# A change to a kernel

A Trainium2 kernel in raw Bass. Each change is traced through the code before it is run; then its result is given, and at the end why.

## The inputs

From the reference program:

~~~python
kernel_name = 'mk_flamingo_gated_d2_seqx_r8_2fed6c'
~~~

The reference program's inputs, by name, type and shape:

~~~text
x: float32 [8, 128, 256]
ctx_2048: float32 [8, 128, 256]
g_xattn: float32 [2]
g_ffn: float32 [2]
L0_xattn_ssm_kernel: float32 [16, 256]
L0_xattn_D: float32 [16]
L0_ffn_w_gate: float32 [256, 8]
L0_ffn_w_gate_up: float32 [8, 256, 256]
L0_ffn_w_down: float32 [8, 128, 256]
L0_ffn_w_sh_gate_up: float32 [256, 1024]
L0_ffn_w_sh_down: float32 [512, 256]
L1_ffn_w_router: float32 [256, 32]
L1_ffn_corr_bias: float32 [32]
L1_ffn_gate_w: float32 [32, 256, 176]
L1_ffn_up_w: float32 [32, 256, 176]
L1_ffn_down_w: float32 [32, 176, 256]
L1_ffn_sh_gate_w: float32 [256, 352]
L1_ffn_sh_up_w: float32 [256, 352]
L1_ffn_sh_down_w: float32 [352, 256]
~~~

## The kernel

This version passes the check below. Parts that the changes do not touch are left out, as marked.

~~~python
from contextlib import ExitStack
import numpy as np
import concourse.bass as bass
from concourse import mybir
from concourse.alu_op_type import AluOpType as ALU
F32 = mybir.dt.float32
F32R = mybir.dt.float32r
BF16 = mybir.dt.bfloat16
U32 = mybir.dt.uint32
ACT = mybir.ActivationFunctionType
AX = mybir.AxisListType
P = 128
B, S, D = 8, 128, 256
T = B * S
KT = D // P
HALF = 512
NHALF = T // HALF
HB = HALF // S
A_HEADS, A_HD = 16, 8
C_HEADS, C_HD = 16, 16
# ... lines 21 to 26 stand in the diff
LOWEST = -3.0e38
EXPERTS = [8, 32]
TOPK = [2, 6]
GROUPS, GSIZE, TOPG = 8, 4, 4
HID = [128, 176]
SHARED = [4, 3]
# ... lines 33 to 35 left out
GU = 2 * KT * P
WCOLS = GU + D
def build(nc, a, out):
    with ExitStack() as ctx:
        def sb(name, shape, dt=F32):
            return ctx.enter_context(nc.sbuf_tensor(name, shape, dt))
        def sem(name):
            return ctx.enter_context(nc.semaphore(name))
        X = sb("X", [P, B, D])
        xh = sb("xh", [P, B, D])
        xT_hi = sb("xT_hi", [P, KT, T], F32R)
        xT_lo = sb("xT_lo", [P, KT, T], F32R)
        ident = sb("ident", [P, P])
        ident_bf = sb("ident_bf", [P, P], BF16)
        gates = sb("gates", [P, 4])
        tgates = sb("tgates", [P, 4])
        bnst = sb("bnst", [P, B, 6])
        mv = sb("mv", [P, B, 2])
        rstd = sb("rstd", [P, B])
        nt1 = sb("nt1", [P, B])
        nt2 = sb("nt2", [P, B])
        magic = sb("magic", [P, B], U32)
# ... lines 58 to 70 stand in the diff
        w_lo = [sb(f"w_lo{k}", [P, WCOLS], F32R) for k in range(2)]
        ARENA = 15 * 1024
        arena = sb("arena", [P, ARENA])
        at = [0]
        def take(*shape):
            n = int(np.prod(shape))
            v = arena[:, at[0]:at[0] + n]
            at[0] += n
            assert at[0] <= ARENA, at[0]
            if len(shape) == 1:
                return v
# ... lines 82 to 89 stand in the diff
        oA = take(KT * B, S)
        at[0] = 0
        sg = take(T)
        hh = take(T)
# ... lines 94 to 101 stand in the diff
        gmask = take(B, GROUPS)
        at[0] = 0
        Sm = [take(HQ, S) for _ in range(2)]
        Pm = [[take(HQ, S) for _ in range(NQ)] for _ in range(2)]
        PTs = [take(HQ, S) for _ in range(2)]
        qc = [take(KT, S) for _ in range(2)]
        xr = [take(D) for _ in range(2)]
        mx = [take(HQ) for _ in range(2)]
        oC = take(C_HEADS, C_HD)
# ... lines 111 to 119 stand in the diff
        norm_ready = sem("norm_ready")
# ... lines 121 to 160 stand in the diff
                for t in range(KT):
                    sp.dma_start(KBD[rows, :, t, h, :], a["ctx_T"][t, rows]).then_inc(in_kbd, 16)
            def expert_loads(n):
                q, R = L[n], ROUTED[n]
                def weights(t, k):
                    sp.wait_ge(q["wlo_d"], t + 1)
                    sp.dma_start(w_raw[:, k, :], a[f"w{n}"][t + 2]).then_inc(w_in[n][k], 16)
# ... lines 168 to 178 left out
                if n == 0:
                    sp.dma_start(comb_dram[0], combT[0:EXPERTS[0], :]).then_inc(q["comb_out"], 16)
                else:
                    rep = HID[1] // CHUNK
# ... lines 183 to 192 stand in the diff
                        t = 2 * i + (SHARED[n] + k)
                        weights(t, (SHARED[n] + k) % 2)
                        sp.wait_ge(q["sc_done"], 4 * i + 2 * (k + 1))
# ... lines 196 to 201 left out
            for q in range(B // 2):
                sp.wait_ge(x_new, 8 + q + 1)
                sp.dma_start(out[2 * q:2 * q + 2].rearrange("b s d -> s b d"), X[:, 2 * q:2 * q + 2, :]).then_inc(out_done, 16)
# ... lines 205 to 227 stand in the diff
                    pool.wait_ge(conv_done, h - 1)
                src = kT3[:, :, bass.ds(h * A_HD, A_HD)]
                pool.tensor_tensor(kv[k], src.unsqueeze(3).broadcast_to([P, KT * B, A_HD, A_HD]),
                                   src.unsqueeze(2).broadcast_to([P, KT * B, A_HD, A_HD]), ALU.mult).then_inc(kv_ready, 1)
            pool.wait_ge(in_kT, 16)
            for k in range(2):
                key_value(k, k, True)
# ... lines 235 to 253 stand in the diff
                    act.wait_ge(w_in[n][k], 16 * (t // 2 + 1) if landed is None else landed)
                    if not (isinstance(t, int) and t < 2):
                        act.wait_ge(q["gu_done"], 2 * t - 2)
                    act.copy(w_hi[k][:, :GU], w_raw[:, k, :GU]).then_inc(q["whi_gu"], 1)
                def step(t, k, landed=None, last=False):
                    if not last:
                        split_gu(t + 1, 1 - k, landed)
                    if not (isinstance(t, int) and t < 2):
                        act.wait_ge(q["down_done"], t - 1)
                    act.copy(w_hi[k][:, GU:], w_raw[:, k, GU:]).then_inc(q["whi_d"], 1)
                    for h in range(NHALF):
                        act.wait_ge(q["gu_done"], 2 * t + (h + 1))
                        act.activation(sg[:, h * HALF:(h + 1) * HALF], bank[2 * h], ACT.Silu).then_inc(q["silu_done"], 1)
                    for h in range(NHALF):
# ... lines 268 to 277 stand in the diff
                    act.activation(rt[1][:, :, 0:E], rt[0][:, :, 0:E], ACT.Exp).then_inc(q["router_act"], 1)
                else:
# ... lines 280 to 300 stand in the diff
                act.wait_ge(q_T, b + 1)
                act.copy(qc[k], bank[6][:, 0:D].rearrange("p (t s) -> p t s", t=KT)).then_inc(q_out, 1)
            def exponentials(b, k, j):
                act.wait_ge(sm_ready, NQ * b + (j + 1))
# ... lines 305 to 326 left out
        def _(dve):
            class Chain:
                def __init__(self):
                    self.n = 0
                def add(self, ins):
                    ins.then_inc(dve_step, 1)
                    self.n += 1
                def wait(self):
                    dve.wait_ge(dve_step, self.n)
                def link(self, ins):
                    self.add(ins)
                    self.wait()
            chain = Chain()
            link = chain.link
# ... lines 341 to 426 stand in the diff
                link(dve.tensor_reduce(rs[0], logits, AX.X, ALU.max))
                dve.tensor_tensor(rt[0][:, :, 0:E], logits, over(rs[0], E), ALU.subtract).then_inc(q["router_in"], 1)
            def route0(q):
                E, K = EXPERTS[0], TOPK[0]
                e, p, sel, c = (rt[k][:, :, 0:E] for k in (1, 2, 3, 4))
# ... lines 432 to 435 left out
                top_mask(p, E, K, sel)
                link(dve.tensor_tensor(c, p, sel, ALU.mult))
# ... lines 438 to 446 stand in the diff
                hi2, lo2 = (rt[k].rearrange("p b e -> p (b e)")[:, 0:B * GROUPS * 2] for k in (4, 5))
                chain.add(dve.tensor_tensor(hi2, pair[:, :, 0], pair[:, :, 1], ALU.max))
                chain.add(dve.tensor_tensor(lo2, pair[:, :, 0], pair[:, :, 1], ALU.min))
                chain.wait()
# ... lines 451 to 460 left out
                fill = rt[4].rearrange("p b e -> p (b e)")[:, 0:B * GROUPS]
                gm = gmask.rearrange("p b g -> p (b g)")
                link(dve.tensor_scalar(fill, gm, 1.0, -LOWEST, ALU.subtract, ALU.mult))
# ... lines 464 to 470 stand in the diff
                def split_gu(t, k):
                    dve.wait_ge(q["whi_gu"], t + 1)
                    dve.tensor_tensor(w_lo[k][:, :GU], w_raw[:, k, :GU], w_hi[k][:, :GU].bitcast(F32),
                                      ALU.subtract).then_inc(q["wlo_gu"], 1)
                def step(t, k, r=None, last=False):
# ... lines 476 to 480 left out
                    for h in range(NHALF):
# ... lines 482 to 486 left out
                            dve.tensor_tensor(hh[:, cols], sg[:, cols], bank[2 * h + 1], ALU.mult).then_inc(q["h_done"], 1)
                        else:
                            index, slot, landed = r
                            if h == 0:
                                dve.wait_ge(c_in[n][slot], landed)
                            dve.tensor_tensor(hh[:, cols], sg[:, cols], cb[slot][:, cols], ALU.mult).then_inc(q["sc_done"], 1)
                            dve.wait_ge(q["sc_done"], 2 * index + (h + 1))
                            dve.tensor_tensor(hh[:, cols], hh[:, cols], bank[2 * h + 1], ALU.mult).then_inc(q["h_done"], 1)
                    for h in range(NHALF):
                        cols = slice(h * HALF, (h + 1) * HALF)
# ... lines 497 to 525 stand in the diff
            def less_maximum(b, j, first=False):
                scores = bank[j].rearrange("p (h s) -> p h s", h=HQ)
                dve.wait_ge(s_ready, NQ * b + (j + 1))
                dve.tensor_reduce(mx[j % 2], scores, AX.X, ALU.max).then_inc(mx_ready, 1)
# ... lines 530 to 533 left out
            def add_heads(b):
                o = bank[7][:, 0:C_HEADS * (C_HD + 1)].rearrange("p (h c) -> p h c", h=C_HEADS)
                dve.wait_ge(pv_ready, b + 1)
                dve.reciprocal(rC[0], o[:, :, C_HD]).then_inc(o_out, 1)
                dve.wait_ge(o_out, 4 * b + 1)
                dve.tensor_scalar(rC[1], rC[0], tgates[:, 1:2], None, ALU.mult).then_inc(o_out, 1)
                dve.wait_ge(o_out, 4 * b + 2)
                dve.tensor_tensor(oC, o[:, :, 0:C_HD], over(rC[1], C_HD), ALU.mult).then_inc(o_out, 1)
# ... lines 542 to 561 stand in the diff
                    attend(2 * i + (1 + k), (1 + k) % 2)
# ... lines 563 to 600 stand in the diff
                    for t in range(KT):
                        c = (b % 2) * D + t * P
                        mm = pe.transpose(bank[q][:, c:c + P], oA[:, t * B + b, :], ident[:])
# ... lines 604 to 614 stand in the diff
                        for g in range(2):
                            m = 0
                            for c in range(KT):
                                w = slice((g * KT + c) * P, (g * KT + c + 1) * P)
                                for wp, xp in ((w_hi[k], xT_hi), (w_hi[k], xT_lo), (w_lo[k], xT_hi)):
                                    mm = pe.matmul(bank[2 * h + g], wp[:, w], xp[:, c, x], start=m == 0, stop=m == 3 * KT - 1)
                                    m += 1
                        mm.then_inc(q["gu_done"], 1)
                def down(t, k, first=False, last=False):
                    pe.wait_ge(q["wlo_d"], t + 1)
                    for h in range(NHALF):
                        pe.wait_ge(q["hlo_done"], 2 * t + (h + 1))
                        x = slice(h * HALF, (h + 1) * HALF)
                        for c in range(KT):
                            w = slice(GU + c * P, GU + (c + 1) * P)
# ... lines 630 to 660 stand in the diff
                    for k in range(2):
                        gate_up(2 * i + (S0 + k), (S0 + k) % 2)
                        down(2 * i + (S0 + k - 1), (S0 + k - 1) % 2)
                for t in range(N - 2, N):
                    gate_up(t, t % 2)
# ... lines 666 to 673 stand in the diff
                            mm = pe.transpose(bank[p][:, c:c + P], yT[:, t, b * S:(b + 1) * S], ident[:])
                    mm.then_inc(q["yT_ready"], 1)
            experts(0, 1, 1)
            def queries(b, k):
# ... lines 678 to 680 left out
                for t in range(KT):
                    mm = pe.transpose(bank[6][:, t * S:(t + 1) * S], xr[k][:, t * P:(t + 1) * P], ident[:])
                mm.then_inc(q_T, 1)
            def scores(b, k, j, first=False):
                if j == 0:
                    pe.wait_ge(q_out, b + 1)
                if not first:
                    pe.wait_ge(sm_ready, NQ * b + (j + 1 - NQ))
                t, h = j // (NQ // KT), HQ * (j % (NQ // KT))
# ... lines 690 to 695 stand in the diff
                        scores(b + 1, 1 - k, j)
                    pe.wait_ge(exp_done, NQ * b + (j + 1))
                    if not (first and j < 2):
                        pe.wait_ge(pt_out, NQ * b + (j - 1))
                    for h in range(HQ):
                        mm = pe.transpose(bank[4 + j % 2][:, h * S:(h + 1) * S], Pm[k][j][:, h, :], ident[:])
# ... lines 702 to 717 stand in the diff
            for j in range(NQ):
                scores(0, 0, j, first=True)
            attend(0, 0, first=True)
            with pe.Fori(0, 2) as i:
                for k in range(2):
                    attend(2 * i + (1 + k), (1 + k) % 2)
# ... lines 724 to 729 stand in the diff
    g, u = (w.reshape(KT, P, n, P).transpose(2, 1, 0, 3).reshape(n, P, KT * P) for w in (gate, up))
    return np.concatenate([g, u, down.reshape(n, P, D)], axis=2)
def _flat(w):
    return w.transpose(1, 0, 2).reshape(D, -1)
def _lay_out(i):
    pad = SHARED[1] * P - i["L1_ffn_sh_gate_w"].shape[1]
# ... lines 736 to 738 left out
    ctx_v = np.ones((S, B, C_HEADS, C_HD + 1), np.float32)
    ctx_v[..., :C_HD] = i["ctx_2048"].transpose(1, 0, 2).reshape(S, B, C_HEADS, C_HD)
    return {
        "x": i["x"],
# ... lines 743 to 749 stand in the diff
        "wr1": i["L1_ffn_w_router"].reshape(KT, P, -1).transpose(1, 0, 2),
        "bias1": i["L1_ffn_corr_bias"],
# ... lines 752 to 771 left out
~~~

## The check

Each version is built for the chip and then run in the instruction-level simulator with its race detector on. The run must end, and the outputs must be finite and agree with the reference within bounds. A version can fail by a data race, a semaphore race, a deadlock, NaN or inf, wrong values, a read of memory that it has not written, or a refusal by the build. The simulator fills memory that was never written with NaN and refuses most reads of bytes that still belong to an earlier tile. The race detector takes semaphore waits and drains, with what follows from them, as order. Queue order serves between TensorE's matmuls and transposes, except in the row-tile case below; on another engine it does not order a compute instruction's write after an earlier compute instruction's read, whatever the distance. It also counts as data races, when nothing orders them, two engines on one PSUM bank and 32-partition quadrant, reads included; two matmuls from different row tiles of one tiling mode into one bank and quadrant; and two Pool instructions in which different Q7 cores both read or both write the same 16 partitions, the cores being counted from each operand's start partition. A wait on an engine's compute instruction covers its earlier compute instructions. Most reads of SBUF or PSUM bytes last written under another tensor's name are refused, padding included.

## Change 1, to the kernel above

~~~diff
--- before.py
+++ after.py
@@ -21,6 +21,7 @@
 TH = P // C_HD
 HQ = 4
 NQ = C_HEADS // HQ
+TOEP = 4
 EPS = 1e-5
 RSQRT_MAGIC = 0x5F3759DF
 MASK = -10000.0 * C_HD ** 0.5
@@ -58,13 +59,11 @@
         V = sb("V", [P, B, C_HEADS, C_HD + 1])
         KBD = sb("KBD", [P, B, KT, TH, S])
         cmask = sb("cmask", [P, HQ, S], BF16)
-        anti = sb("anti", [P, D])
-        skipD = sb("skipD", [P, A_HEADS])
+        lag_rows = sb("lag_rows", [A_HEADS, P + D])
+        skip = sb("skip", [A_HEADS, 1])
         w_raw = sb("w_raw", [P, 2, WCOLS])
         bias1 = sb("bias1", [P, EXPERTS[1]])
         wr = [sb(f"wr{n}", [P, KT, EXPERTS[n]]) for n in range(2)]
-        wr_hi = [sb(f"wr_hi{n}", [P, KT, EXPERTS[n]], F32R) for n in range(2)]
-        wr_lo = [sb(f"wr_lo{n}", [P, KT, EXPERTS[n]], F32R) for n in range(2)]
         h_hi = [sb(f"h_hi{k}", [P, T], F32R) for k in range(2)]
         h_lo = [sb(f"h_lo{k}", [P, T], F32R) for k in range(2)]
         w_hi = [sb(f"w_hi{k}", [P, WCOLS], F32R) for k in range(2)]
@@ -82,8 +81,7 @@
             names = "abcd"[:len(shape)]
             return v.rearrange(f"p ({' '.join(names)}) -> p {' '.join(names)}", **dict(zip(names, shape)))
         kT = take(KT, B, S)
-        toep = take(A_HEADS, D)
-        toepD = [take(D) for _ in range(2)]
+        toep = [take(D) for _ in range(TOEP)]
         kv = [take(KT * B, A_HD, A_HD) for _ in range(2)]
         prod = [take(KT * B, A_HD, A_HD) for _ in range(2)]
         qT = take(KT, T)
@@ -94,8 +92,12 @@
         cb = [take(T) for _ in range(2)]
         combT = take(T)
         yT = take(KT, T)
+        xT = take(KT, T)
         rt = [take(B, EXPERTS[1]) for _ in range(8)]
-        scan = [take(B, 16 + EXPERTS[1]) for _ in range(2)]
+        half_words = take(5, B, 16 + EXPERTS[1]).rearrange("p n b e -> p (n b e)").bitcast(BF16)
+        counts = half_words.rearrange("p (n b e) -> p n b e", n=10, b=B)
+        scan = [counts[:, n, :, :] for n in range(2)]
+        ties, picked = counts[:, 2, :, 0:EXPERTS[1]], counts[:, 3, :, 0:EXPERTS[1]]
         top8 = take(B, 8)
         rs = [take(B) for _ in range(3)]
         comb = take(B, EXPERTS[1])
@@ -111,9 +113,11 @@
         rC = [take(C_HEADS) for _ in range(2)]
         psum = ctx.enter_context(nc.psum_tensor("psum", [P, 8, HALF], F32))
         bank = [psum[:, k, :] for k in range(8)]
-        in_x, in_kT, in_V, in_gates, in_small, in_kbd = (sem(n) for n in
-            ("in_x", "in_kT", "in_V", "in_gates", "in_small", "in_kbd"))
-        in_toep = [sem(f"in_toep{k}") for k in range(2)]
+        in_x = [sem(f"in_x{h}") for h in range(NHALF)]
+        in_kT, in_V, in_gates, in_small, in_kbd = (sem(n) for n in
+            ("in_kT", "in_V", "in_gates", "in_small", "in_kbd"))
+        in_lags, lags_ready, lags_out = sem("in_lags"), sem("lags_ready"), sem("lags_out")
+        in_toep = [sem(f"in_toep{k}") for k in range(TOEP)]
         pool_const, pool_kbd0, pool_v1 = sem("pool_const"), sem("pool_kbd0"), sem("pool_v1")
         dve_step = sem("dve_step")
         act_gates = sem("act_gates")
@@ -121,40 +125,46 @@
         xt_ready = sem("xt_ready")
         xt_out = sem("xt_out")
         xlo_ready = sem("xlo_ready")
-        wr_hi_done, wr_lo_done = sem("wr_hi_done"), sem("wr_lo_done")
-        kv_ready, toepD_ready, conv_done, prod_ready, conv_out = (sem(n) for n in
-            ("kv_ready", "toepD_ready", "conv_done", "prod_ready", "conv_out"))
+        kv_ready, conv_done, prod_ready, conv_out = (sem(n) for n in
+            ("kv_ready", "conv_done", "prod_ready", "conv_out"))
         oT_ready = sem("oT_ready")
         x_new = sem("x_new")
         names = ("logits", "logits_kept", "router_in", "router_act", "comb_ready", "comb_T", "comb_copied",
                  "comb_out", "whi_gu", "whi_d", "wlo_gu", "wlo_d", "gu_done", "down_done", "silu_done",
-                 "sc_done", "h_done", "hhi_done", "hlo_done", "y_copied", "yT_ready")
+                 "sc_done", "h_done", "hhi_done", "hlo_done", "y_bank", "y_copied", "yT_ready", "x_full")
         L = [{name: sem(f"{name}{n}") for name in names} for n in range(2)]
         w_in = [[sem(f"w_in{n}_{k}") for k in range(2)] for n in range(2)]
         c_in = [[sem(f"c_in{n}_{k}") for k in range(2)] for n in range(2)]
         (xr_ready, q_T, q_out, s_ready, mx_ready, sm_ready, exp_done, pt_ready, pt_out, pv_ready, o_out) = (
             sem(n) for n in ("xr_ready", "q_T", "q_out", "s_ready", "mx_ready", "sm_ready", "exp_done",
                              "pt_ready", "pt_out", "pv_ready", "o_out"))
+        c_stats = sem("c_stats")
         out_done = sem("out_done")
         comb_dram = [nc.dram_tensor("comb_rows0", (EXPERTS[0], T), F32, kind="Internal").ap(),
                      nc.dram_tensor("comb_rows1", (ROUTED[1] * P // CHUNK, T), F32, kind="Internal").ap()]
+        lag_dram = nc.dram_tensor("lag_rows_dram", (A_HEADS, P + D), F32, kind="Internal").ap()
         def over(ap, *shape):
             return ap.unsqueeze(len(ap.shape)).broadcast_to([*ap.shape, shape[0]])
-        NORMS_AHEAD = [0, B, 2 * B]
+        XBANK = [[2, 3], [5, 6]]
         routed_pairs = [ROUTED[n] // 2 for n in range(2)]
         block = ctx.enter_context(nc.Block())
         @block.sync
         def _(sp):
+            sp.dma_start(lag_rows[:, P:], a["lags"]).then_inc(in_lags, 16)
+            sp.dma_start(skip[:], a["skip"].unsqueeze(1)).then_inc(in_lags, 16)
             sp.dma_start(kT, a["ctx_T_rev"]).then_inc(in_kT, 16)
-            toep_src = a["lags"]
-            def toeplitz(h0, n):
-                return bass.AP(toep_src.tensor, toep_src.offset + h0 * (P + D) + 1, [[1, P], [P + D, n], [1, D]])
-            sp.dma_start(toep[:, 0:2, :], toeplitz(0, 2)).then_inc(in_toep[0], 16)
-            sp.dma_start(X[:], a["x"].rearrange("b s d -> s b d")).then_inc(in_x, 16)
-            sp.dma_start(toep[:, 2:, :], toeplitz(2, A_HEADS - 2)).then_inc(in_toep[1], 16)
-            for k in range(2):
-                sp.dma_start(w_raw[:, k, :], a["w0"][k]).then_inc(w_in[0][k], 16)
-            sp.dma_start(V[:], a["ctx_v"]).then_inc(in_V, 16)
+            sp.wait_ge(lags_ready, 2)
+            sp.dma_start(lag_dram, lag_rows[:]).then_inc(lags_out, 16)
+            sp.wait_ge(lags_out, 16)
+            toeplitz = bass.AP(lag_dram.tensor, lag_dram.offset + 1, [[1, P], [P + D, A_HEADS], [1, D]])
+            def load_toep(h, k):
+                sp.dma_start(toep[k], toeplitz[:, bass.ds(h, 1), :].rearrange("p o l -> p (o l)")).then_inc(in_toep[k], 16)
+            for k in range(TOEP):
+                load_toep(k, k)
+            with sp.Fori(1, A_HEADS // TOEP) as i:
+                for k in range(TOEP):
+                    sp.wait_ge(conv_done, TOEP * i + (k + 1 - TOEP))
+                    load_toep(TOEP * i + k, k)
             sp.wait_ge(pool_kbd0, 1)
             for h in range(TH):
                 rows = slice(h * C_HD, (h + 1) * C_HD)
@@ -183,10 +193,11 @@
                     sp.dma_start(comb_dram[1].rearrange("(e c) t -> e c t", c=rep),
                                  combT[0:EXPERTS[1], :].unsqueeze(1).broadcast_to([EXPERTS[1], rep, T])
                                  ).then_inc(q["comb_out"], 16)
+                weights(2, 0)
                 sp.wait_ge(q["comb_out"], 16)
                 for k in range(2):
                     combine(k, k)
-                for t in range(2, SHARED[n]):
+                for t in range(3, SHARED[n]):
                     weights(t, t % 2)
                 with sp.Fori(0, routed_pairs[n] - 1) as i:
                     for k in range(2):
@@ -205,23 +216,12 @@
             sp.wait_ge(out_done, 16 * (B // 2))
         @block.gpsimd
         def _(pool):
-            pool.memset(ident[:], 0.0).then_inc(pool_const, 1)
-            pool.memset(ident_bf[:], 0.0).then_inc(pool_const, 1)
-            pool.memset(anti[:], 0.0).then_inc(pool_const, 1)
-            pool.memset(cmask[:], 0.0).then_inc(pool_const, 1)
-            pool.wait_ge(pool_const, 4)
-            pool.affine_select(out=anti[:], in_=anti[:], compare_op=ALU.not_equal, fill=1.0,
-                               base=-(P - 1), pattern=[[1, D]], channel_multiplier=1).then_inc(pool_const, 1)
-            for m in (ident, ident_bf):
+            def diagonal(m, n):
+                pool.memset(m[:], 0.0).then_inc(pool_const, 1)
+                pool.wait_ge(pool_const, n)
                 pool.affine_select(out=m[:], in_=m[:], compare_op=ALU.not_equal, fill=1.0,
                                    base=0, pattern=[[-1, P]], channel_multiplier=1).then_inc(pool_const, 1)
-            pool.affine_select(out=cmask[:], in_=cmask[:], compare_op=ALU.is_ge, fill=MASK,
-                               base=0, pattern=[[0, HQ], [-1, S]], channel_multiplier=1).then_inc(pool_const, 1)
-            pool.dma_start(gates[:], a["gates"].unsqueeze(0).broadcast_to([P, 4])).then_inc(in_gates, 16)
-            pool.dma_start(skipD[:], a["skip"].unsqueeze(0).broadcast_to([P, A_HEADS])).then_inc(in_gates, 16)
-            pool.dma_start(bias1[:], a["bias1"].unsqueeze(0).broadcast_to([P, EXPERTS[1]])).then_inc(in_small, 16)
-            for n in range(2):
-                pool.dma_start(wr[n][:], a[f"wr{n}"]).then_inc(in_small, 16)
+            diagonal(ident, 1)
             kT3 = kT.rearrange("p t b s -> p (t b) s")
             def key_value(h, k, first):
                 if not first:
@@ -235,19 +235,31 @@
             with pool.Fori(1, A_HEADS // 2) as i:
                 for k in range(2):
                     key_value(2 * i + k, k, False)
+            diagonal(ident_bf, 3)
+            pool.memset(cmask[:], 0.0).then_inc(pool_const, 1)
+            pool.wait_ge(pool_const, 5)
+            pool.affine_select(out=cmask[:], in_=cmask[:], compare_op=ALU.is_ge, fill=MASK,
+                               base=0, pattern=[[0, HQ], [-1, S]], channel_multiplier=1).then_inc(pool_const, 1)
             pool.memset(KBD[:], 0.0).then_inc(pool_kbd0, 1)
             pool.wait_ge(in_V, 16)
             pool.memset(V[:, :, :, C_HD:], 1.0).then_inc(pool_v1, 1)
         @block.scalar
         def _(act):
-            act.wait_ge(in_gates, 32)
+            for h in range(NHALF):
+                act.dma_start(X[:, h * HB:(h + 1) * HB, :],
+                              a["x"][h * HB:(h + 1) * HB].rearrange("b s d -> s b d")).then_inc(in_x[h], 16)
+            act.dma_start(gates[:], a["gates"].unsqueeze(0).broadcast_to([P, 4])).then_inc(in_gates, 16)
+            for k in range(2):
+                act.dma_start(w_raw[:, k, :], a["w0"][k]).then_inc(w_in[0][k], 16)
+            for n in range(2):
+                act.dma_start(wr[n][:], a[f"wr{n}"]).then_inc(in_small, 16)
+            act.dma_start(bias1[:], a["bias1"].unsqueeze(0).broadcast_to([P, EXPERTS[1]])).then_inc(in_small, 16)
+            act.dma_start(V[:], a["ctx_v"]).then_inc(in_V, 16)
+            act.wait_ge(in_gates, 16)
             act.activation(tgates[:], gates[:], ACT.Tanh).then_inc(act_gates, 1)
             for n, (h, t) in enumerate((h, t) for h in range(2) for t in range(KT)):
                 act.wait_ge(xt_ready, n + 1)
                 act.copy(qT[:, t, h * HALF:(h + 1) * HALF], bank[2 * t + h]).then_inc(xt_out, 1)
-            act.wait_ge(in_small, 48)
-            for n in range(2):
-                act.copy(wr_hi[n][:], wr[n][:]).then_inc(wr_hi_done, 1)
             def experts(n, transposed):
                 q, S0, N = L[n], SHARED[n], NT[n]
                 def split_gu(t, k, landed=None):
@@ -268,10 +280,13 @@
                         cols = slice(h * HALF, (h + 1) * HALF)
                         act.wait_ge(q["h_done"], 2 * t + (h + 1))
                         act.copy(h_hi[k][:, cols], hh[:, cols]).then_inc(q["hhi_done"], 1)
-                for m, (h, t) in enumerate((h, t) for h in range(2) for t in range(KT)):
+                split_gu(0, 0)
+                halves = [(m, h, t) for m, (h, t) in enumerate((h, t) for h in range(NHALF) for t in range(KT))]
+                for m, h, t in halves:
                     act.wait_ge(xt_ready, 4 * transposed + m + 1)
-                    act.copy(xT_hi[:, t, h * HALF:(h + 1) * HALF], bank[2 * t + h]).then_inc(xt_out, 1)
-                split_gu(0, 0)
+                    act.copy(xT_hi[:, t, h * HALF:(h + 1) * HALF], bank[XBANK[h][t]]).then_inc(xt_out, 1)
+                for m, h, t in halves:
+                    act.copy(xT[:, t, h * HALF:(h + 1) * HALF], bank[XBANK[h][t]]).then_inc(q["x_full"], 1)
                 E = EXPERTS[n]
                 if n == 0:
                     act.wait_ge(q["router_in"], 1)
@@ -280,21 +295,21 @@
                     act.wait_ge(q["logits"], 1)
                     act.activation(rt[1][:, :, 0:E], bank[4][:, 0:B * E].rearrange("p (b e) -> p b e", b=B),
                                    ACT.Sigmoid).then_inc(q["logits_kept"], 1)
-                for t in range(2):
+                for t in range(3):
                     step(t, t % 2)
                 for h in range(NHALF):
                     act.wait_ge(q["comb_T"], h + 1)
                     act.copy(combT[0:E, h * HALF:(h + 1) * HALF], bank[h][0:E, :]).then_inc(q["comb_copied"], 1)
-                for t in range(2, S0):
+                for t in range(3, S0):
                     step(t, t % 2)
                 with act.Fori(0, routed_pairs[n] - 1) as i:
                     for k in range(2):
                         step(2 * i + (S0 + k), (S0 + k) % 2, 16 * i + 16 * ((S0 + k + 1) // 2 + 1))
                 step(N - 2, N % 2)
                 step(N - 1, (N - 1) % 2, last=True)
-                for t in range(KT):
-                    for h in range(NHALF):
-                        act.wait_ge(q["down_done"], N)
+                for h in range(NHALF):
+                    for t in range(KT):
+                        act.wait_ge(q["y_bank"], KT * h + t + 1)
                         act.copy(yT[:, t, h * HALF:(h + 1) * HALF], bank[4 + 2 * t + h]).then_inc(q["y_copied"], 1)
             experts(0, 1)
             def queries(b, k):
@@ -341,86 +356,85 @@
             link(dve.memset(magic[:], RSQRT_MAGIC + 1))
             def statistics():
                 for b in range(B):
-                    chain.add(dve.bn_stats(bnst[:, b, :], X[:, b, :]))
-                chain.wait()
-                for b in range(B):
                     chain.add(dve.bn_aggr(mv[:, b, :], bnst[:, b, :]))
                 chain.wait()
                 link(dve.tensor_scalar(nt2[:], mv[:, :, 1], EPS, None, ALU.add))
                 link(dve.tensor_scalar(nt1[:].bitcast(U32), nt2[:].bitcast(U32), 1, 0xFFFFFFFF,
                                        ALU.logical_shift_right, ALU.bitwise_xor))
                 link(dve.tensor_tensor(rstd[:].bitcast(U32), nt1[:].bitcast(U32), magic[:], ALU.add))
-                for _ in range(4):
+                for _ in range(3):
                     link(dve.scalar_tensor_tensor(out=nt1[:], in0=rstd[:], scalar=-0.5, in1=rstd[:], op0=ALU.mult, op1=ALU.mult))
                     link(dve.tensor_tensor(nt1[:], nt1[:], nt2[:], ALU.mult))
                     link(dve.scalar_tensor_tensor(out=rstd[:], in0=nt1[:], scalar=1.5, in1=rstd[:], op0=ALU.add, op1=ALU.mult))
-            def layer_norm():
-                statistics()
-                for b in range(B):
+            def batch_statistics(b):
+                chain.add(dve.bn_stats(bnst[:, b, :], X[:, b, :]))
+            def norm_rows(b0, b1):
+                for b in range(b0, b1):
                     dve.tensor_scalar(xh[:, b, :], X[:, b, :], mv[:, b, 0:1], rstd[:, b:b + 1],
                                       ALU.subtract, ALU.mult).then_inc(norm_ready, 1)
-            def lag_zero(h, k, first):
+            q3 = qT.rearrange("p t (b s) -> p (t b) s", b=B)
+            def weigh(h, k, first=False):
+                dve.wait_ge(conv_done, h + 1)
                 if not first:
-                    dve.wait_ge(conv_done, h - 1)
-                dve.scalar_tensor_tensor(out=toepD[k], in0=anti[:], scalar=skipD[:, bass.ds(h, 1)], in1=toep[:, bass.ds(h, 1), :].rearrange("p o d -> p (o d)"),
-                                         op0=ALU.mult, op1=ALU.add).then_inc(toepD_ready, 1)
-            q3 = qT.rearrange("p t (b s) -> p (t b) s", b=B)
-            def contract(h, k):
-                dve.wait_ge(conv_done, h + 1)
+                    dve.wait_ge(conv_out, h - 1)
                 y = psum[:, 4 + 2 * k:6 + 2 * k, :].rearrange("p t (b j i) -> p (t b) j i", b=B, j=A_HD)
                 q = q3[:, :, bass.ds(h * A_HD, A_HD)].unsqueeze(2).broadcast_to([P, KT * B, A_HD, A_HD])
                 dve.tensor_tensor(prod[k], y, q, ALU.mult).then_inc(prod_ready, 1)
+            def reduce(h, k):
                 dve.wait_ge(prod_ready, h + 1)
                 dve.tensor_reduce(oA[:, :, bass.ds(h * A_HD, A_HD)], prod[k], AX.X, ALU.add).then_inc(conv_out, 1)
-            dve.wait_ge(in_toep[0], 16)
-            dve.wait_ge(in_gates, 32)
-            dve.wait_ge(pool_const, 8)
+            dve.memset(lag_rows[:, 0:P], 0.0).then_inc(lags_ready, 1)
+            dve.wait_ge(in_lags, 32)
+            dve.tensor_tensor(lag_rows[:, P:P + 1], lag_rows[:, P:P + 1], skip[:], ALU.add).then_inc(lags_ready, 1)
+            for b in range(B):
+                if b % HB == 0:
+                    dve.wait_ge(in_x[b // HB], 16)
+                batch_statistics(b)
+            chain.wait()
+            statistics()
+            norm_rows(0, B)
+            dve.wait_ge(xt_out, 4)
             for k in range(2):
-                lag_zero(k, k, True)
-            dve.wait_ge(in_x, 16)
-            layer_norm()
-            dve.wait_ge(in_toep[1], 16)
-            dve.wait_ge(xt_out, 4)
+                weigh(k, k, first=True)
+            reduce(0, 0)
             with dve.Fori(0, A_HEADS // 2 - 1) as i:
                 for k in range(2):
-                    contract(2 * i + k, k)
-                    lag_zero(2 * i + (k + 2), k, False)
-            for k in range(2):
-                contract(A_HEADS - 2 + k, k)
-            dve.wait_ge(act_gates, 1)
-            def add_banks(ready, gate):
+                    weigh(2 * i + (2 + k), k)
+                    reduce(2 * i + (1 + k), 1 - k)
+            reduce(A_HEADS - 1, 1)
+            def add_banks(ready, gate, before):
                 for q in range(B // 2):
                     dve.wait_ge(ready, q + 1)
-                    dve.scalar_tensor_tensor(out=X[:, 2 * q:2 * q + 2, :].rearrange("p b d -> p (b d)"), in0=bank[q],
-                                             scalar=tgates[:, gate:gate + 1],
-                                             in1=X[:, 2 * q:2 * q + 2, :].rearrange("p b d -> p (b d)"),
+                    rows = X[:, 2 * q:2 * q + 2, :].rearrange("p b d -> p (b d)")
+                    dve.scalar_tensor_tensor(out=rows, in0=bank[q], scalar=tgates[:, gate:gate + 1], in1=rows,
                                              op0=ALU.mult, op1=ALU.add).then_inc(x_new, 1)
-            add_banks(oT_ready, 0)
-            dve.wait_ge(x_new, 4)
-            dve.wait_ge(wr_hi_done, 2)
-            for n in range(2):
-                dve.tensor_tensor(wr_lo[n][:], wr[n][:], wr_hi[n][:].bitcast(F32), ALU.subtract).then_inc(wr_lo_done, 1)
+                    if before < 8:
+                        dve.wait_ge(x_new, before + q + 1)
+                        for b in (2 * q, 2 * q + 1):
+                            batch_statistics(b)
+                chain.wait()
             def top_mask(v, E, K, sel):
                 for b in range(B):
                     chain.add(dve.max(out=top8[:, b, :], in_=v[:, b, :]))
                 chain.wait()
                 kth = top8[:, :, K - 1:K].broadcast_to([P, B, E])
-                eq = rt[7][:, :, 0:E]
-                chain.add(dve.tensor_tensor(sel, v, kth, ALU.is_gt))
-                chain.add(dve.tensor_tensor(eq, v, kth, ALU.is_equal))
+                above, tied = picked[:, :, 0:E], ties[:, :, 0:E]
+                chain.add(dve.tensor_tensor(above, v, kth, ALU.is_gt))
+                chain.add(dve.tensor_tensor(tied, v, kth, ALU.is_equal))
                 chain.wait()
-                chain.add(dve.tensor_reduce(rs[0], sel, AX.X, ALU.add))
-                chain.add(dve.tensor_copy(scan[0][:, :, 16:16 + E], eq))
+                chain.add(dve.tensor_reduce(rs[0], above, AX.X, ALU.add))
+                cur, shift = 0, 1
+                first = scan[0][:, :, 16:16 + E]
+                chain.add(dve.tensor_copy(first, tied))
                 chain.wait()
-                link(dve.tensor_scalar(rs[1], rs[0], -1.0, float(K), ALU.mult, ALU.add))
-                cur, shift = 0, 1
+                chain.add(dve.tensor_scalar(rs[1], rs[0], -1.0, float(K), ALU.mult, ALU.add))
                 while shift < E:
                     link(dve.tensor_tensor(scan[1 - cur][:, :, 16:16 + E], scan[cur][:, :, 16:16 + E],
                                            scan[cur][:, :, 16 - shift:16 - shift + E], ALU.add))
                     cur, shift = 1 - cur, 2 * shift
                 link(dve.tensor_tensor(scan[1 - cur][:, :, 16:16 + E], scan[cur][:, :, 16:16 + E], over(rs[1], E), ALU.is_le))
-                link(dve.tensor_tensor(eq, eq, scan[1 - cur][:, :, 16:16 + E], ALU.mult))
-                link(dve.tensor_tensor(sel, sel, eq, ALU.add))
+                link(dve.tensor_tensor(tied, tied, scan[1 - cur][:, :, 16:16 + E], ALU.mult))
+                link(dve.tensor_tensor(sel, above, tied, ALU.add))
             def softmax_in(q, E):
                 logits = bank[4][:, 0:B * E].rearrange("p (b e) -> p b e", b=B)
                 dve.wait_ge(q["logits"], 1)
@@ -438,9 +452,9 @@
                 link(dve.tensor_reduce(rs[0], c, AX.X, ALU.add))
                 link(dve.reciprocal(rs[1], rs[0]))
                 dve.tensor_tensor(comb[:, :, 0:E], c, over(rs[1], E), ALU.mult).then_inc(q["comb_ready"], 1)
-            def route1(q):
-                E, K = EXPERTS[1], TOPK[1]
-                score, sfc, sel = rt[1], rt[2], rt[3]
+            def groups1(q):
+                E = EXPERTS[1]
+                score, sfc = rt[1], rt[2]
                 dve.wait_ge(q["logits_kept"], 1)
                 link(dve.tensor_tensor(sfc, score, bias1[:].unsqueeze(1).broadcast_to([P, B, E]), ALU.add))
                 pair = sfc.rearrange("p b (x y) -> p (b x) y", y=2)
@@ -464,7 +478,9 @@
                 s4 = sfc.rearrange("p b (g e) -> p (b g) e", e=GSIZE)
                 link(dve.tensor_tensor(s4, s4, over(gm, GSIZE), ALU.mult))
                 link(dve.tensor_tensor(s4, s4, over(fill, GSIZE), ALU.add))
-                top_mask(sfc, E, K, sel)
+            def route1(q):
+                score, sfc, sel = rt[1], rt[2], rt[3]
+                top_mask(sfc, EXPERTS[1], TOPK[1], sel)
                 dve.tensor_tensor(comb, score, sel, ALU.mult).then_inc(q["comb_ready"], 1)
             def experts(n, transposed):
                 q, S0, N = L[n], SHARED[n], NT[n]
@@ -497,29 +513,42 @@
                         dve.wait_ge(q["hhi_done"], 2 * t + (h + 1))
                         dve.tensor_tensor(h_lo[k][:, cols], hh[:, cols], h_hi[k][:, cols].bitcast(F32),
                                           ALU.subtract).then_inc(q["hlo_done"], 1)
-                for m, (h, t) in enumerate((h, t) for h in range(2) for t in range(KT)):
-                    cols = slice(h * HALF, (h + 1) * HALF)
-                    dve.wait_ge(xt_out, 4 * transposed + m + 1)
-                    dve.tensor_tensor(xT_lo[:, t, cols], bank[2 * t + h], xT_hi[:, t, cols].bitcast(F32),
-                                      ALU.subtract).then_inc(xlo_ready, 1)
-                split_gu(0, 0)
-                for s in scan:
-                    chain.add(dve.memset(s[:, :, 0:16], 0.0))
+                def low(h):
+                    for t in range(KT):
+                        cols = slice(h * HALF, (h + 1) * HALF)
+                        dve.wait_ge(xt_out, 4 * transposed + KT * h + t + 1)
+                        dve.tensor_tensor(xT_lo[:, t, cols], bank[XBANK[h][t]], xT_hi[:, t, cols].bitcast(F32),
+                                          ALU.subtract).then_inc(xlo_ready, 1)
+                statistics()
+                norm_rows(0, 6)
+                low(0)
+                norm_rows(6, B)
+                low(1)
                 if n == 0:
                     softmax_in(q, EXPERTS[0])
+                else:
+                    groups1(q)
                 step(0, 0)
+                step(1, 1)
                 (route0 if n == 0 else route1)(q)
-                for t in range(1, S0):
+                for t in range(2, S0):
                     step(t, t % 2)
                 with dve.Fori(0, routed_pairs[n] - 1) as i:
                     for k in range(2):
                         step(2 * i + (S0 + k), (S0 + k) % 2, (2 * i + k, k, 16 * i + 16))
                 for k in range(2):
                     step(N - 2 + k, (N + k) % 2, (ROUTED[n] - 2 + k, k, 16 * routed_pairs[n]), last=k == 1)
-            layer_norm()
+            def split_first(n):
+                dve.wait_ge(L[n]["whi_gu"], 1)
+                dve.tensor_tensor(w_lo[0][:, :GU], w_raw[:, 0, :GU], w_hi[0][:, :GU].bitcast(F32),
+                                  ALU.subtract).then_inc(L[n]["wlo_gu"], 1)
+            split_first(0)
+            for c in counts[:, 0, :, 0:16], counts[:, 1, :, 0:16]:
+                chain.add(dve.memset(c, 0.0))
+            dve.wait_ge(act_gates, 1)
+            add_banks(oT_ready, 0, 0)
             experts(0, 1)
-            add_banks(L[0]["yT_ready"], 2)
-            dve.wait_ge(x_new, 8)
+            add_banks(L[0]["yT_ready"], 2, 4)
             def normed(b, k):
                 dve.tensor_scalar(xr[k], X[:, bass.ds(b, 1), :].rearrange("p o d -> p (o d)"), mv[:, bass.ds(b, 1), 0:1].rearrange("p o c -> p (o c)"), rstd[:, bass.ds(b, 1)],
                                   ALU.subtract, ALU.mult).then_inc(xr_ready, 1)
@@ -542,20 +571,22 @@
                 dve.wait_ge(o_out, 4 * b + 3)
                 xb = X[:, bass.ds(b, 1), :].rearrange("p o d -> p (o d)")
                 dve.tensor_tensor(xb, xb, oC.rearrange("p h c -> p (h c)"), ALU.add).then_inc(o_out, 1)
+                dve.wait_ge(o_out, 4 * b + 4)
+                dve.bn_stats(bnst[:, bass.ds(b, 1), :].rearrange("p o c -> p (o c)"), xb).then_inc(c_stats, 1)
             statistics()
             for b in range(2):
                 normed(b, b)
             for j in range(NQ):
                 less_maximum(0, j, first=True)
             def attend(b, k, first=False, last=False, ahead=True):
-                if not first:
-                    add_heads(b - 1)
                 if ahead:
                     dve.wait_ge(q_out, b + 1)
                     normed(b + 2, k)
-                if not last:
-                    for j in range(NQ):
+                for j in range(NQ):
+                    if not last:
                         less_maximum(b + 1, j)
+                    if j == 0 and not first:
+                        add_heads(b - 1)
             attend(0, 0, first=True)
             with dve.Fori(0, 2) as i:
                 for k in range(2):
@@ -563,38 +594,43 @@
             attend(5, 1)
             attend(6, 0, ahead=False)
             attend(7, 1, last=True, ahead=False)
+            split_first(1)
+            for c in counts[:, 0, :, 0:16], counts[:, 1, :, 0:16]:
+                chain.add(dve.memset(c, 0.0))
             add_heads(7)
-            dve.wait_ge(o_out, 4 * B)
-            layer_norm()
+            dve.wait_ge(c_stats, B)
             experts(1, 2)
-            add_banks(L[1]["yT_ready"], 3)
+            add_banks(L[1]["yT_ready"], 3, 8)
         @block.tensor
         def _(pe):
-            def transpose_norm(n):
+            def transpose_norm(n, banks):
                 for h in range(NHALF):
                     for t in range(KT):
                         for b in range(h * HB, (h + 1) * HB):
                             pe.wait_ge(norm_ready, B * n + b + 1)
                             c = (b - h * HB) * S
-                            mm = pe.transpose(bank[2 * t + h][:, c:c + S], xh[:, b, t * P:(t + 1) * P], ident[:])
+                            mm = pe.transpose(bank[banks[h][t]][:, c:c + S], xh[:, b, t * P:(t + 1) * P], ident[:])
                         mm.then_inc(xt_ready, 1)
-            def convolve(h, k, first):
+            def convolve(h, slot, landed, first=False):
+                k = slot % 2
                 pe.wait_ge(kv_ready, h + 1)
-                pe.wait_ge(toepD_ready, h + 1)
+                pe.wait_ge(in_toep[slot], landed)
                 if not first:
                     pe.wait_ge(prod_ready, h - 1)
-                near, far = toepD[k][:, 0:P], toepD[k][:, P:D]
+                near, far = toep[slot][:, 0:P], toep[slot][:, P:D]
                 kv0, kv1 = (kv[k][:, t * B:(t + 1) * B].rearrange("p b j i -> p (b j i)") for t in range(KT))
                 pe.matmul(bank[4 + 2 * k], near, kv0, start=True, stop=True)
                 pe.matmul(bank[5 + 2 * k], far, kv0, start=True, stop=False)
                 pe.matmul(bank[5 + 2 * k], near, kv1, start=False, stop=True).then_inc(conv_done, 1)
             for k in range(2):
-                convolve(k, k, True)
-            pe.wait_ge(pool_const, 8)
-            transpose_norm(0)
-            with pe.Fori(1, A_HEADS // 2) as i:
-                for k in range(2):
-                    convolve(2 * i + k, k, False)
+                convolve(k, k, 16, first=True)
+            pe.wait_ge(pool_const, 2)
+            transpose_norm(0, [[0, 2], [1, 3]])
+            for k in range(2, TOEP):
+                convolve(k, k, 16)
+            with pe.Fori(1, A_HEADS // TOEP) as i:
+                for k in range(TOEP):
+                    convolve(TOEP * i + k, k, 16 * i + 16)
             pe.wait_ge(conv_out, A_HEADS)
             for q in range(B // 2):
                 for b in (2 * q, 2 * q + 1):
@@ -604,11 +640,13 @@
                 mm.then_inc(oT_ready, 1)
             def experts(n, norm, transposed):
                 q, S0, N, E = L[n], SHARED[n], NT[n], EXPERTS[n]
-                transpose_norm(norm)
-                def gate_up(t, k, first=False, half0_after=None):
+                transpose_norm(norm, XBANK)
+                def gate_up(t, k, first=False):
                     pe.wait_ge(q["wlo_gu"], t + 1)
                     for h in range(NHALF):
-                        if not first:
+                        if first:
+                            pe.wait_ge(xlo_ready, 4 * (transposed - 1) + KT * (h + 1))
+                        else:
                             pe.wait_ge(q["silu_done"], 2 * t + (h - 1))
                             pe.wait_ge(q["h_done"], 2 * t + (h - 1))
                         x = slice(h * HALF, (h + 1) * HALF)
@@ -630,31 +668,33 @@
                             for m, (wp, hp) in enumerate(((w_hi[k], h_hi[k]), (w_hi[k], h_lo[k]), (w_lo[k], h_hi[k]))):
                                 mm = pe.matmul(bank[4 + 2 * c + h], wp[:, w], hp[:, x], start=first and m == 0,
                                                stop=last and m == 2, skip_group_check=True)
-                    mm.then_inc(q["down_done"], 1)
-                pe.wait_ge(xlo_ready, 4 * (transposed - 1) + 4)
-                pe.wait_ge(wr_lo_done, 2)
+                            if last:
+                                mm.then_inc(q["y_bank"], 1)
+                    if not last:
+                        mm.then_inc(q["down_done"], 1)
+                pe.wait_ge(in_small, 48)
                 for b in range(B):
-                    m = 0
+                    pe.wait_ge(q["x_full"], KT * (b // HB + 1))
                     for c in range(KT):
-                        for xp, wp in ((xT_hi, wr_hi[n]), (xT_hi, wr_lo[n]), (xT_lo, wr_hi[n])):
-                            mm = pe.matmul(bank[4][:, b * E:(b + 1) * E], xp[:, c, b * S:(b + 1) * S], wp[:, c, :],
-                                           start=m == 0, stop=m == 3 * KT - 1)
-                            m += 1
+                        mm = pe.matmul(bank[4][:, b * E:(b + 1) * E], xT[:, c, b * S:(b + 1) * S], wr[n][:, c, :],
+                                       start=c == 0, stop=c == KT - 1)
                 mm.then_inc(q["logits"], 1)
                 gate_up(0, 0, first=True)
                 gate_up(1, 1)
                 pe.wait_ge(q["router_in" if n == 0 else "logits_kept"], 1)
                 down(0, 0, first=True)
+                gate_up(2, 0)
+                down(1, 1)
                 pe.wait_ge(q["comb_ready"], 1)
-                pe.wait_ge(q["silu_done"], 3)
-                pe.wait_ge(q["h_done"], 3)
+                pe.wait_ge(q["silu_done"], 5)
+                pe.wait_ge(q["h_done"], 5)
                 for h in range(NHALF):
                     for b in range(h * HB, (h + 1) * HB):
                         c = (b - h * HB) * S
                         mm = pe.transpose(bank[h][0:E, c:c + S], comb[:, b, 0:E], ident[:])
                     mm.then_inc(q["comb_T"], 1)
                 pe.wait_ge(q["comb_copied"], 2)
-                for t in range(2, S0):
+                for t in range(3, S0):
                     gate_up(t, t % 2)
                     down(t - 1, (t - 1) % 2)
                 with pe.Fori(0, routed_pairs[n] - 1) as i:
@@ -666,8 +706,7 @@
                     down(t - 1, (t - 1) % 2)
                 down(N - 1, (N - 1) % 2, last=True)
                 for p in range(B // 2):
-                    if p == 0:
-                        pe.wait_ge(q["y_copied"], KT * NHALF)
+                    pe.wait_ge(q["y_copied"], KT * (2 * p // HB + 1))
                     for b in (2 * p, 2 * p + 1):
                         for t in range(KT):
                             c = (b % 2) * D + t * P
@@ -690,6 +729,17 @@
                 pe.matmul(bank[j], ident_bf[:], cmask[:].rearrange("p h s -> p (h s)"), start=True, stop=False)
                 pe.matmul(bank[j], qc[k][:, t, :], KBD[:, bass.ds(b, 1), t, h:h + HQ, :].rearrange("p o h s -> p (o h s)"),
                           start=False, stop=True).then_inc(s_ready, 1)
+            def values(b, j, wait_out=True):
+                pe.wait_ge(pt_out, NQ * b + (j + 1))
+                if j == 0 and wait_out:
+                    pe.wait_ge(o_out, 4 * b - 1)
+                for h in range(HQ):
+                    head = HQ * j + h
+                    c = head * (C_HD + 1)
+                    mm = pe.matmul(bank[7][:, c:c + C_HD + 1], PTs[j % 2][:, h, :],
+                                   V[:, bass.ds(b, 1), head, :].rearrange("p o c -> p (o c)"), start=True, stop=True)
+                if j == NQ - 1:
+                    mm.then_inc(pv_ready, 1)
             def attend(b, k, first=False, last=False, ahead=True):
                 for j in range(NQ):
                     if not last:
@@ -702,16 +752,12 @@
                     mm.then_inc(pt_ready, 1)
                     if j == 1 and ahead:
                         queries(b + 2, k)
-                    pe.wait_ge(pt_out, NQ * b + (j + 1))
-                    if j == 0 and not first:
-                        pe.wait_ge(o_out, 4 * b - 1)
-                    for h in range(HQ):
-                        head = HQ * j + h
-                        c = head * (C_HD + 1)
-                        mm = pe.matmul(bank[7][:, c:c + C_HD + 1], PTs[j % 2][:, h, :],
-                                       V[:, bass.ds(b, 1), head, :].rearrange("p o c -> p (o c)"), start=True, stop=True)
-                mm.then_inc(pv_ready, 1)
+                    if j > 0:
+                        values(b, j - 1, wait_out=not first)
+                    elif not first:
+                        values(b - 1, NQ - 1)
             pe.wait_ge(pool_v1, 1)
+            pe.wait_ge(pool_const, 6)
             pe.wait_ge(in_kbd, 16 * TH * KT)
             for b in range(2):
                 queries(b, b)
@@ -724,6 +770,7 @@
             attend(5, 1)
             attend(6, 0, ahead=False)
             attend(7, 1, last=True, ahead=False)
+            values(7, NQ - 1)
             experts(1, 2, 2)
 def _pack(gate, up, down):
     n = gate.shape[1] // P
@@ -743,7 +790,7 @@
         "ctx_T": ctx_T,
         "ctx_T_rev": ctx_T[:, ::-1].transpose(1, 0, 2, 3),
         "ctx_v": ctx_v,
-        "lags": np.pad(i["L0_xattn_ssm_kernel"], ((0, 0), (P, 0))),
+        "lags": i["L0_xattn_ssm_kernel"],
         "skip": i["L0_xattn_D"],
         "gates": np.concatenate([i["g_xattn"], i["g_ffn"]]),
         "wr0": i["L0_ffn_w_gate"].reshape(KT, P, -1).transpose(1, 0, 2),
~~~

### Trace

1. Hunks in order.
- TOEP = 4 is added. `anti`, `skipD`, `wr_hi` and `wr_lo` go; `lag_rows` and `skip` come.
- Arena: `toep` becomes four slots, `xT` is added, and `counts` is a BF16 view holding `scan`, `ties` and `picked`.
- Semaphores: `in_x[h]`, `in_lags`, `lags_ready`, `lags_out`, four `in_toep`, `y_bank`, `x_full` and `c_stats`. DRAM gains `lag_rows_dram`, and `XBANK = [[2, 3], [5, 6]]` is defined.
- SP: lag staging through DRAM, a `load_toep` loop, and `weights(2, 0)` moved before the `comb_out` wait.
- Pool: `diagonal` reordered around the kv work; its loads move to ACT.
- ACT: initial loads, `xT` copies from PSUM, `split_gu(0, 0)` first, three steps before `combT`, and `y_bank` waits.
- DVE: statistics split up, `weigh`/`reduce`, `low(h)`, `groups1`, `split_first`, `top_mask` in BF16, and `add_heads` moved.
- PE: `convolve` by slot, fp32 logits from `xT`, an earlier `gate_up(2, 0)`, and `values` split from `attend`.
- Host: `lags` is no longer padded.

2. Lag staging. Does the padded row have the right content? `lag_rows[:, 0:P]` is zeroed, the DMA fills `P:`, and `dve.wait_ge(in_lags, 32)` precedes the add into column P. SP waits for `lags_ready` 2, stores, then waits for `lags_out` 16 before reading the DRAM back, as the Trainium skill on DMA asks for dependent transfers. The pattern reads element p + 1 + l of row h, at most 127 + 1 + 255 = 383 of 384. Lag 0 falls at p + l = 127, the old anti-diagonal. Closed.

3. Toeplitz ring. At i = 1, k = 0, SP waits for `conv_done` 1, so head 0 has left slot 0. At i = 3, k = 3 it waits for 12, the count after head 11. PE waits for 16*i + 16 on that slot: 32 at i = 1 and 64 at i = 3. Two loads of one slot never overlap, because the reload follows a convolution that waited for the previous load. Closed.

4. `weigh`/`reduce`. `weigh(2, 0)` waits for `conv_out` 1, meaning `reduce(0, 0)` has read `prod[0]`. `reduce(1, 1)` waits for `prod_ready` 2. In the last trip, `weigh(15, 1)` waits for `conv_out` 14, then `reduce(14, 0)` and the trailing `reduce(15, 1)` follow. PE head h waits for `prod_ready` h - 1, so its PSUM pair has been read. Closed.

5. Arena offsets, in fp32 elements. Phase A: kT 0..2048, toep ..3072, kv ..5120, prod ..7168, qT ..9216, oA ..11264. Phase B: sg and hh ..2048, cb ..4096, combT ..5120, yT ..7168, xT ..9216, rt ..11264, counts ..13184, end 13592 of 15360. Phase C ends at 7464. Do the early memsets of `counts` hit `oA`, which PE is transposing, or the phase C buffers? They start at 11264, exactly past oA and well past phase C. Closed.

6. New three-step order. PE `gate_up(2, 0)` needs `wlo_gu` 3 (split in DVE's step 1), `silu_done` 3 and `h_done` 3, all available before routing. The `comb` transposes overwrite banks 0 and 1 after `silu_done` 5 and `h_done` 5, which are tile 2's first-half reads. ACT's step 2 needs tile 3 at count 32 and `down_done` 1. SP's `weights(2, 0)` needs `wlo_d` 3 from DVE's step 2, which does not wait for `comb_out`. For n = 1, S0 = 3 and the loop's first landed value is 48, the third load of slot 0. The head of `expert_loads` is omitted, but no printed cycle appears.

7. Tail counts. The last `down` raises `y_bank` in the order h, c. ACT waits for KT*h + t + 1 and reads `bank[4 + 2 * t + h]`, the matching bank. `down_done` stops at N - 1, while the last printed wait needs N - 2. Closed.

8. Who else touches the `XBANK` banks? ACT runs
`act.copy(xT_hi[...], bank[XBANK[h][t]]).then_inc(xt_out, 1)`
for banks 2, 3, 5, 6, then without any wait
`act.copy(xT[...], bank[XBANK[h][t]]).then_inc(q["x_full"], 1)`
for 2, 3, 5, 6 again. DVE's `low(h)` reads the same banks after only
`dve.wait_ge(xt_out, 4 * transposed + KT * h + t + 1)`.
Can ACT's second copy of a bank be unordered with DVE's subtraction from it?

9. First half, banks 2 and 3. DVE issues `low(0)` before `norm_rows(6, B)`. PE's h = 1 transposes need the rows 6 and 7 through `norm_ready`; a wait on a DVE instruction covers its earlier ones, so `low(0)` is finished. ACT's hi copy m = 2 needs those transposes, and every `xT` copy follows it. Banks 2 and 3 are therefore ordered.

10. Second half, transposed = 1. `low(1)`, t = 0, waits for `xt_out` 4 + 2 + 0 + 1 = 7, the hi copy of bank 5, and reads bank 5. ACT continues: hi copy of bank 6 (count 8), `xT` from 2, from 3, from 5, from 6. Nothing ACT waits for after the hi copy of bank 6 comes from DVE; `xlo_ready` is awaited only by PE. DVE does not wait for `x_full` before its read; only PE does. Thus DVE's read and ACT's `xT` read of bank 5 have no order in either direction. Bank 6 is the same: DVE needs `xt_out` 8, and ACT reads it again three copies later. The later PE logits wait orders neither reader against the other.

11. Does read against read count? The Trainium skill on PSUM says ScalarE and VectorE reading one bank × quadrant together raise `PSUM_COLLISION`, and the check counts reads too. All 128 partitions are accessed, so every quadrant is shared. ACT may well reach bank 5 later in time, since two `xT` copies intervene, but elapsed time is not a wait. n = 1 has the same pattern with transposed = 2.

12. Remaining places. The fp32 logits matmuls wait for `in_small` 48 (three loads) and `x_full` 2 or 4. `gate_up(0, 0)` follows them and waits for `xlo_ready`, so its overwrite of banks 2 and 3 is safe. BF16 counts reach at most 32 and are exact. `c_stats` reaches 8 before the final statistics. `values(b - 1, NQ - 1)` waits for `pt_out` 4b, and the one for b = 7 follows the last `attend`. `add_heads` after the j = 0 maximum forms no cycle: PE's value work waits only for `pt_out` and for earlier output steps. `x_new` reaches 12, as the output loop needs.

13. Forecast. Most of the reordering is covered by counts. The unordered pair in step 10 is present on every schedule: ACT's second read of banks 5 and 6 against DVE's `low(1)`. It is met first in expert phase 0, before any output. A race report for a shared PSUM bank is expected; values would probably stay correct if the race were ignored.

Verdict before the run: it fails with a data race (chance of passing: 12 in 100).

### Result

The version failed with a data race.

~~~text
PsumBankConflict: PSUM bank conflict (core 0): Activation READ(psum) and the earlier DVE READ(psum) both use PSUM bank 5, partitions 0-31, and nothing orders them: the earlier instruction is DVE instruction #117 and engine Activation is only synchronized with DVE instructions through #116.
Prior Instruction I-1016 : DVE TensorTensor wait:S[xt_out]>=7 out=[dt.float32r@xT_lo_set+512:[[2048, 128], [1, 512]]] in=[dt.float32@psum_set+2560:[[4096, 128], [1, 512]], dt.float32@xT_hi_set+512:[[2048, 128], [1, 512]]] op=AluOpType.subtract  update:S[xlo_ready]++1
Current Instruction I-355 : ACT TensorCopy out=[dt.float32@arena_set+7680:[[15360, 128], [1, 512]]] in=[dt.float32@psum_set+2560:[[4096, 128], [1, 512]]]  update:S[x_full0]++1
~~~

## Trying a fix

Steps 8 to 11 found this fault. DVE instruction #117 is `low(1)` at t = 0 for n = 0, released by `xt_out` 7; the Activation reader is the `xT` copy that raises `x_full0`, and ACT knows DVE only through #116. ACT must wait for `xlo_ready` per bank before each second read.

~~~diff
--- before.py
+++ after.py
@@ -287,4 +287,5 @@
                     act.copy(xT_hi[:, t, h * HALF:(h + 1) * HALF], bank[XBANK[h][t]]).then_inc(xt_out, 1)
                 for m, h, t in halves:
+                    act.wait_ge(xlo_ready, 4 * (transposed - 1) + m + 1)
                     act.copy(xT[:, t, h * HALF:(h + 1) * HALF], bank[XBANK[h][t]]).then_inc(q["x_full"], 1)
                 E = EXPERTS[n]
~~~

Each `xT` copy now follows DVE's subtraction from the same bank: thresholds 1 to 4 for n = 0 and 5 to 8 for n = 1. No cycle arises, since `low(h)` waits only for hi copies, all issued before the first new wait. The remaining risk is a second fault in the large reordering, such as the routing or attention counts, that the first one hid; the printed counts there close. Chance of passing: 80 in 100.

The patched version passed the check.

The run confirms that ordering ACT's second read of each `XBANK` bank after DVE's subtraction removes the report, and that no second fault shows in the simulator; the patched version was not run on a chip. It cures the fault. Freedom for ACT's `xT` copies to run ahead of DVE is given up; the waits for banks 2 and 3 repeat an order already there. The thresholds 5 to 8 assume a left-out ACT call.

## Why change 1 failed

The rule is in the check: two engines on one PSUM bank and quadrant need an order, reads included. The Trainium skill on PSUM agrees: ScalarE and VectorE reads of one bank and quadrant at once raise `PSUM_COLLISION` and mostly return wrong data. Before change 1 ACT read each bank once, and DVE followed after `xt_out`. A chip would be harmed whenever the two reads overlap in time (not run).

The trace in hindsight. The forecast was right; step 10 decided it and named the reported pair.
Step 1, "its loads move to ACT": the `skip` load moves from Pool to SP; of Pool's loads only `gates`, `bias1` and `wr` move to ACT.
Step 6, "`silu_done` 3 and `h_done` 3": that is the first half; the second half of `gate_up(2, 0)` needs 4 of each.
Step 10, "three copies later": ACT's second read of bank 6 is the fourth copy after its hi copy.
Step 10, "Nothing ACT waits for after the hi copy of bank 6 comes from DVE": this holds only up to the end of the `xT` copies; ACT later waits for DVE's `router_in` (n = 0) and `h_done`. The unordered pair stands.
Step 13, "values would probably stay correct": for overlapping reads on the chip, the Trainium skill on PSUM says mostly wrong data.
Step 6 leans on omitted loader and step lines. The message confirms step 5's `xT` offset; the patched version, which keeps the other changes, settles the remaining doubts for the simulator only.

To carry over. When a change adds a second PSUM read on one engine while another engine also reads that bank and quadrant, look for an order between those two reads in one direction, by a wait or by a chain of waits through another engine. An order after the first read does not cover the second, and read against read counts on ScalarE and VectorE.
